# Adaptive normalisation, causal attention and a routed mixture of experts

A Trainium2 kernel in raw Bass, and a series of changes to it. Each change is traced through the code, then its result is given.

Attention runs as 32 steps, eight batches by four groups of four heads, and TensorE, ScalarE and VectorE each walk a `step(b, g)` of their own with an inner loop over k from 0 to 10. For step s = 4b + g, TensorE issues `nat` for step s + 2, `scores` for step s, and `values` products that accumulate four key blocks into `psO`; ScalarE turns scores into `probs` with `exps` and copies `psO` to `oT` in `keep_values`. VectorE reduces row maxima and, in `normalise`, divides the transposed result that `turn_values` put in `psM`. The bank `psM` serves many short jobs, and `take` makes each new TensorE owner wait for the semaphore by which the last reader released it. Everything between engines is ordered by counting semaphores such as `t_full`, `exp_done`, `pv_done`, `oT_ready`, `og_full` and `og_done`; the mixture-of-experts stages follow.

## The inputs

The reference program's inputs, by name, type and shape:

~~~text
L0_attn_x: float32 [8, 512, 128]
L0_attn_Wq: float32 [128, 128]
L0_attn_Wk: float32 [128, 128]
L0_attn_Wv: float32 [128, 128]
L0_attn_Wo: float32 [128, 128]
L0_attn_gamma: float32 [128]
L0_attn_beta: float32 [128]
L0_ffn_conf_w: float32 [8, 128]
L0_ffn_conf_b: float32 [8]
L0_ffn_gate_w: float32 [8, 512, 128]
L0_ffn_up_w: float32 [8, 512, 128]
L0_ffn_down_w: float32 [8, 128, 512]
L0_ffn_wealth: float32 [8]
L0_c: float32 [8, 128]
L0_wmod: float32 [128, 768]
~~~

## The kernel

This version passes the check below. Parts that the changes do not touch are left out, as marked.

~~~python
from contextlib import ExitStack
import concourse.bass as bass
from concourse import mybir
ALU = mybir.AluOpType
ACT = mybir.ActivationFunctionType
AX = mybir.AxisListType
F32 = mybir.dt.float32
BF16 = mybir.dt.bfloat16
I32 = mybir.dt.int32
P = 128
B = 8
S = 512
E = 128
H = 16
D = E // H
TB = S // P
G = 4
J = H // G
NT = B * TB
PARTS = 3
MPARTS = 2
KROWS = D * PARTS * PARTS
KALL = MPARTS + KROWS
TRIO = 3
KMASK = KALL + -(-P // TRIO)
SPAN = 50
FAINT = -24
PAT = 64
STEPS = B * G
SOFTMAX_SCALE = float(D) ** -0.5
EPS = 1e-5
BIG = -1.0e30
NAT = 11
UNITS = 10
NBANKS, TBANKS = 4, 2
CHUNKS = (0, 1, 3, 2)
NX = 8
FF = 512
FC = FF // P
REGION = B * S + P
ROW = 132
TOK = B * S
FTILES = (2 * TOK) // P + NX - 1
PAIR = 2 * TB
YROWS = 2 * TOK + 2 * NX * P + TB
XROWS = NX * REGION + NX * P
U = 6
TURNS = -(-FTILES // U)
LAST = FTILES - U * (TURNS - 1)
LINKS = 27
HEAD = 5
FULL_B = 5
# ... lines 53 to 64 left out
def exp_blocks(u):
    if u < J:
        return [(0, u, 0)]
    if u < 2 * J:
        return [(0, u - J, 1), (384, u - J, 3)]
    return [(0, 2 * (u - 2 * J), 2), (256, 2 * (u - 2 * J) + 1, 2)]
def probs_block(sb):
    return {0: (0, 512, J), 1: (512 * J, 512, 2 * J), 3: (512 * J + 384, 512, 2 * J), 2: (1024 * J, 256, UNITS)}[sb]
def freed_by(unit, units, banks):
    return banks if unit >= banks else units - max(u for u in range(units) if u % banks == unit) + unit
def adaln_attention_moe(nc, x, cT, wmod, wqT, wkT, wvT, woT, gamma, beta,
                        confT, conf_b, wealth, gateT, upT, downT, out):
    qd = nc.dram_tensor("q_parts_dram", [B * E, PARTS, PARTS, S], BF16, kind="Internal").ap()
    kd = nc.dram_tensor("k_parts_dram", [B * E, PARTS, PARTS, S], BF16, kind="Internal").ap()
    xd = nc.dram_tensor("dispatched", [XROWS, ROW], F32, kind="Internal").ap()
    yd = nc.dram_tensor("expert_out", [YROWS, E], F32, kind="Internal").ap()
    with ExitStack() as ctx:
        def sb(name, shape, dt=F32):
            return ctx.enter_context(nc.sbuf_tensor(name, shape, dt))
        sems = {}
        def sem(name):
            sems[name] = ctx.enter_context(nc.semaphore(name))
            return sems[name]
        psN = ctx.enter_context(nc.psum_tensor("psN", [P, NBANKS, 512], F32))
        psT = ctx.enter_context(nc.psum_tensor("psT", [P, TBANKS, 512], F32))
        psO = ctx.enter_context(nc.psum_tensor("psO", [P, 512], F32))
        psM = ctx.enter_context(nc.psum_tensor("psM", [P, 512], F32))
# ... lines 92 to 255 left out
        def carve(space, *shape):
            n = 1
            for d in shape:
                n *= d
            v = space[0][:, space[1]:space[1] + n]
            space[1] += n
            if len(shape) == 1:
                return v
            names = "abc"[:len(shape)]
            return v.rearrange("p (" + " ".join(names) + ") -> p " + " ".join(names),
                               **dict(zip(names, shape)))
        sg, hh = ([carve(space_p, FF) for _ in range(2)] for _ in range(2))
        ew = [carve(space_w, 2, FF) for _ in range(2)]
        xgT = [carve(space_p, P) for _ in range(2)]
        over_thr = passed_by[:, 0:NX * NT].rearrange("p (e i) -> p e i", e=NX)
        xg = [carve(space_k, ROW) for _ in range(U)]
        ysb = [carve(space_k, E) for _ in range(U)]
        padrows = carve(space_q, 2 * NX, ROW)
        rows_last = carve(space_k, TB, ROW)
        def h_bank(b):
            return psT[:, 0] if isinstance(b, int) and b == B - 2 else psM
        def rows_of(b):
            return rows_last if isinstance(b, int) and b == B - 1 else rows
        yp = [probs[:, b // 4, b % 4 * 2 * TB * E:(b % 4 + 1) * 2 * TB * E].rearrange("p (k n e) -> p k n e", k=2, n=TB)
              for b in range(B)]
        def slots_of(b):
            return slots_last if isinstance(b, int) and b == B - 1 else slots
        passed = {e: sem(f"passed_{e}") for e in ("sp", "pe", "dve", "pool")}
        def hold(name, eng, s, value):
            eng.wait_ge(s, value)
            if not isinstance(value, int):
                eng.sem_inc(passed[name], 1)
        def step_at(b, g, n):
            return b + (g + n) // G, (g + n) % G
        def has_earlier(b):
            return not (isinstance(b, int) and b == 0)
        def there(b, g, n):
            return not isinstance(b, int) or 0 <= G * b + g + n < STEPS
        def has_batch(b):
            return not isinstance(b, int) or 0 <= b < B
        EARLY = 4
        LATER = {0: 4, 1: 5, 2: 6, 4: 7}
        def all_steps(step):
            for s in range(STEPS):
                step(s // G, s % G)
        def pairs_in(eng, first):
            for u in range(U):
                eng.wait_ge(y_out[u], 16 * (TURNS if u < LAST else TURNS - 1))
            for b in range(first, B, 2):
                eng.dma_start(yp[b].rearrange("p k n e -> p (k n e)"),
# ... lines 306 to 309 left out
        def _(sp):
            def x_load(b):
                sp.dma_start(xall[:, b], x[b].rearrange("(n p) e -> p n e", p=P)).then_inc(x_in[b], 16)
            sp.dma_start(cs[:], cT).then_inc(c_in, 16)
            x_load(0)
            sp.dma_start(wm, wmod).then_inc(wm_in, 16)
            for dst, src in ((wq, wqT), (wk, wkT), (wv, wvT), (wo, woT)):
                sp.dma_start(dst[:], src).then_inc(w_in, 16)
            sp.dma_start(gam[:], gamma).then_inc(w_in, 16)
            sp.dma_start(bet[:], beta).then_inc(w_in, 16)
            x_load(1)
            sp.dma_start(conf_w[:], confT).then_inc(fc_in, 16)
            sp.dma_start(confb[:], conf_b).then_inc(fc_in, 16)
            sp.dma_start(wealth_bc[:], wealth.broadcast_to([P, NX])).then_inc(fc_in, 16)
            for b in range(2, B):
                x_load(b)
            def parts_out(b, parts, ready, dst):
                hold("sp", sp, ready, b + 1)
                for i in range(PARTS):
                    sp.dma_start(dst(bass.ds(b * E, E), i), parts[:]).then_inc(qk_out, 16)
            def q_out(b):
                parts_out(b, qparts, q_parts, lambda rows, i: qd[rows, :, i, :])
            def k_out(b):
                parts_out(b, kparts, k_parts, lambda rows, i: kd[rows, i, :, :])
            def stacks_in(b, g):
                sp.dma_start(qst[g][0:MPARTS].rearrange("p j (n t) -> p (j n) t", t=P),
                             zero_b[0:MPARTS].unsqueeze(1).broadcast_to([MPARTS, J * TB, P])).then_inc(st_in[g], 16)
                for dst, src in ((qst[g], qd), (kst[g], kd)):
                    sp.dma_start(dst[MPARTS:KALL], src[bass.ds(b * E + g * J * D, J * D)]
                                 .rearrange("(j d) a b t -> (d a b) j t", j=J)).then_inc(st_in[g], 16)
            def max_rows(b, g):
                hold("sp", sp, m_row, 4 * b + g + 1)
                for a in range(MPARTS):
                    sp.dma_start(qst[g][a:a + 1].rearrange("p j (n t) -> p (j n) t", t=P),
                                 mrow[a * J * TB:(a + 1) * J * TB, :]).then_inc(m_in[g], 16)
            def step(b, g):
                if there(b, g, -1) and there(b, g, 3):
                    if g == 1:
                        hold("sp", sp, qk_out, 96 * (b + 2))
                    hold("sp", sp, t_full, UNITS * (4 * b + g))
                    stacks_in(*step_at(b, g, 3))
                if there(b, g, 1):
                    max_rows(*step_at(b, g, 1))
                if g == 0 and has_batch(b + 1):
                    q_out(b + 1)
                    k_out(b + 1)
                if isinstance(b, int) and 1 <= G * b + g <= 6:
                    for i in (2 * (G * b + g - 1), 2 * (G * b + g - 1) + 1):
                        dst, src = ((gu_w[:, :, 0], gateT), (gu_w[:, :, 1], upT), (down_w, downT))[i // 4]
                        e = slice(i % 4 * (NX // 4), (i % 4 + 1) * (NX // 4))
                        sp.dma_start(dst[:, e], src[:, e]).then_inc(ew_in, 16)
            sp.wait_ge(ones_set, 1)
            sp.dma_start(kst_all[0:MPARTS].rearrange("p g j (n t) -> p (g j n) t", t=P),
                         ones_b[:].unsqueeze(1).broadcast_to([MPARTS, H * TB, P])).then_inc(ones_in, 16)
            sp.wait_ge(zeroed, 5)
            q_out(0)
            k_out(0)
            hold("sp", sp, qk_out, 96)
            for g in range(G):
                sp.wait_ge(qpat_set, g + 1)
                sp.wait_ge(kpat_set, g + 1)
                stacks_in(0, g)
            max_rows(0, 0)
            all_steps(step)
            def tile_in(i, u):
                j = U * i + u
                if not (isinstance(i, int) and i == 0):
                    hold("sp", sp, xgT_full, j - U + 1)
                    hold("sp", sp, dsc_chain, 5 * (j - U + 1))
                row = sp.value_load(tile_row_i[0:1, bass.ds(j, 1)], min_val=0, max_val=XROWS - P)
                sp.dma_start(xg[u], xd[bass.ds(row, P), :]).then_inc(xg_in[u], 16)
            def pads_out_of(e):
                if e == 0:
                    sp.wait_ge(dispatch_ready, 1)
                    sp.dma_start(xd[NX * REGION:XROWS, :].rearrange("(n p) c -> p n c", p=P), padrows[:, NX:, :]
                                 ).then_inc(pads_out, 16)
                    sp.wait_ge(dispatch_ready, 2)
# ... lines 387 to 410 left out
        def _(pe):
            bank = [None]
            def take(free=None):
                if bank[0] is not None:
                    pe.wait_ge(*bank[0])
                bank[0] = free
            def nat(b, g, k):
# ... lines 418 to 429 left out
            def scores(b, g, u):
# ... lines 431 to 441 left out
                mm.then_inc(t_full, 1)
            def values(b, g, c):
                if c == 0:
                    if g == 0:
                        pe.wait_ge(v_ready, b + 1)
                    if not (isinstance(b, int) and b == 0 and g == 0):
                        pe.wait_ge(oT_ready, 4 * b + g)
                blk = CHUNKS[c]
                base, stride, units = probs_block(blk)
                pe.wait_ge(exp_done, UNITS * (4 * b + g) + units)
                w = S - P * blk
                for j in range(J):
                    o = base + stride * j
                    mm = pe.matmul(psO[32 * j:32 * j + 32, blk * P:S], vaug[:, blk, g * J + j, :],
                                   probs[:, g % 2, o:o + w], start=(c == 0), stop=(c == TB - 1))
                mm.then_inc(pv_done, 1)
            def turn_values(b, g):
                take((og_done, 4 * b + g + 1))
                pe.wait_ge(oT_ready, 4 * b + g + 1)
                for n in range(TB):
                    mm = pe.transpose(psM[:, n * P:(n + 1) * P], oT[:, n * P:(n + 1) * P], identf[:])
                mm.then_inc(og_full, 1)
            def turn_max(b, g):
                take((m_row, 4 * b + g + 1))
                hold("pe", pe, m_parts, 4 * b + g + 1)
                pe.transpose(psM[:].bitcast(BF16)[0:MPARTS * J * TB, 0:P], mparts[:].rearrange("p a j n -> p (a j n)"),
                             identb[:]).then_inc(mT_full, 1)
            def turn_x(b):
                take((hT_ready, b + 1))
                pe.wait_ge(xn_ready, b + 1)
                for n in range(TB):
                    mm = pe.transpose(psM[:, n * P:(n + 1) * P], xn[:, n, :], identf[:])
                mm.then_inc(xT_full, 1)
            def project_q(b):
                take((q_r1, b + 1))
                pe.matmul(psM[:], wq[:], hT[:], start=True, stop=True).then_inc(q_full, 1)
            def project_k(b):
                take((k_r1, b + 1))
                pe.matmul(psM[:], wk[:], hT[:], start=True, stop=True).then_inc(k_full, 1)
            def project_v(b):
                take((v_tmp, b + 1))
                for n in range(TB):
                    mm = pe.matmul(psM[:, n * P:(n + 1) * P], hT[:, n * P:(n + 1) * P], wv[:], start=True, stop=True)
                mm.then_inc(v_full, 1)
            def turn_attn(b):
                take((lnT_ready, b + 1))
                pe.wait_ge(onn_ready, b + 1)
                for n in range(TB):
                    mm = pe.transpose(psM[:, n * P:(n + 1) * P], onn[:, n, :], identf[:])
                mm.then_inc(lnT_full, 1)
            def project_o(b):
                take((proj_ready, b + 1))
                for n in range(TB):
                    mm = pe.matmul(psM[:, n * P:(n + 1) * P], lnT[:, n * P:(n + 1) * P], wo[:], start=True, stop=True)
                mm.then_inc(wo_full, 1)
            def spread(b, bank):
                pe.matmul(bank, rowsel[:, b, :], mod8[:].rearrange("p i e -> p (i e)"),
                          start=True, stop=True).then_inc(bc_full, 1)
# ... lines 500 to 517 left out
            def rank(b):
                if h_bank(b) is psM:
                    take((r_chain, LINKS * b + 21))
                else:
                    pe.wait_ge(z_ready, b + 1)
                pe.wait_ge(taken_chain, 5 * b + 6)
                pe.matmul(h_bank(b)[:, 0:TB * NX], before_t[:], both[:].rearrange("p n e -> p (n e)"), start=True, stop=False)
                pe.matmul(h_bank(b)[:, 0:TB * NX], ones[:], taken[:, 0:TB].rearrange("p n e -> p (n e)"),
                          start=False, stop=True).then_inc(slot_full, 1)
            def count_head():
                take((head_counted, 1))
                pe.wait_ge(taken_chain, 5 * FULL_B + 1)
                pe.matmul(psM[:, 0:NX], ones[:], taken[:, TB], start=True, stop=True).then_inc(count_full, 1)
            def count_all():
                take()
                pe.wait_ge(taken_chain, 5 * B + 1)
                pe.matmul(psM[:, 0:NX], ones[:], taken[:, TB], start=True, stop=True).then_inc(count_full, 1)
            def step(b, g):
                for k in range(NAT):
                    if there(b, g, 2):
                        nat(*step_at(b, g, 2), k)
                    if k < UNITS:
                        scores(b, g, k)
                    if k == 1 and g == 2 and has_batch(b - 2):
                        rank(b - 2)
                    if k == 2 and g == 2 and has_batch(b - 1):
                        turn_attn(b - 1)
                    if k == (3 if g == 2 else 2) and there(b, g, -2):
                        turn_values(*step_at(b, g, -2))
                    if k == (5 if g == 2 else 4) and there(b, g, 1):
                        turn_max(*step_at(b, g, 1))
                    if k in (1, 3, 5) and there(b, g, -1):
                        values(*step_at(b, g, -1), (k + 1) // 2)
                    if k == 9:
                        values(b, g, 0)
                    if isinstance(b, int) and k == 9 and 4 * b + g in LATER:
                        take((bc_ready, LATER[4 * b + g] + 1))
                        spread(LATER[4 * b + g], psM[:])
                    if g == 3 and has_batch(b + 2):
                        if k == 8:
                            turn_x(b + 2)
                        if k == 10:
                            project_q(b + 2)
                    if g == 0 and has_batch(b - 2):
                        if k == 8:
                            turn_h(b - 2)
                        if k == 10:
                            experts(b - 2)
                    if has_batch(b + 1):
                        if g == 0 and k == 5:
                            project_k(b + 1)
# ... lines 569 to 591 left out
            for b in range(EARLY):
                if b >= TBANKS:
                    pe.wait_ge(bc_ready, b - TBANKS + 1)
                spread(b, psT[:, b % TBANKS])
            pe.wait_ge(ones_in, 16)
            for k in range(NAT):
                nat(0, 0, k)
            turn_max(0, 0)
            for k in range(NAT):
                nat(0, 1, k)
            pe.wait_ge(bc_ready, EARLY)
            turn_x(1)
            project_q(1)
            pe.wait_ge(fc_in, 48)
            pe.wait_ge(f_const, 2)
            all_steps(step)
            L = B - 1
            turn_values(L, 2)
            for c in range(1, TB):
                values(L, 3, c)
            def between(j):
                if j == 0:
                    turn_values(L, 3)
                if j == 3:
                    turn_attn(L)
                    turn_h(L - 1)
                if j == 4:
                    project_o(L)
                if j == 5:
                    experts(L - 1)
                if j == 9:
                    turn_h(L)
                if j == 10:
                    rank(L - 1)
                    experts(L)
                if j == 15:
                    rank(L)
                if j == 17:
                    count_all()
# ... lines 631 to 636 left out
            def gate_up(i, u):
# ... lines 638 to 642 left out
                for half, bank, full in ((0, psG, g_full), (1, psU, u_full)):
                    for c in range(FC):
                        mm = pe.matmul(bank[par][:, c * P:(c + 1) * P], ew[par][:, half, c * P:(c + 1) * P], xgT[par],
                                       start=True, stop=True)
                    mm.then_inc(full, 1)
            def down(i, u):
                j, par = U * i + u, u % 2
# ... lines 650 to 657 left out
            def at(i, u):
                return i + u // U, u % U
# ... lines 660 to 680 left out
        def _(act):
            act.wait_ge(c_in, 16)
            nc.scalar.activation(cse[:], cs[:], ACT.Exp, scale=-1.0).then_inc(c_exp, 1)
            def q_pattern(g):
                nc.scalar.activation(qst[g][PAT:P].rearrange("p j (n t) -> p (j n) t", t=P),
                                     qpat[PAT:P].unsqueeze(1).broadcast_to([P - PAT, J * TB, P]), ACT.Copy
                                     ).then_inc(qpat_set, 1)
            def h_norm(b, tiles=range(TB)):
                if 0 in tiles:
                    act.wait_ge(rsr_ready, b + 1)
                    if has_earlier(b):
                        act.wait_ge(h2_ready, b)
                for n in tiles:
# ... lines 694 to 706 left out
                    last.then_inc(xn_ready, 1)
            def o_norm(b, tiles=range(TB)):
                if 0 in tiles:
                    act.wait_ge(rso_ready, b + 1)
                    if has_earlier(b):
                        act.wait_ge(lnT_full, b)
                for n in tiles:
                    last = nc.scalar.activation(onn[:, n, :], on[:, n, :], ACT.Identity, scale=rstdO[:, n:n + 1],
                                                bias=shiftO[:, n:n + 1])
                if TB - 1 in tiles:
                    last.then_inc(onn_ready, 1)
            def shift_in(b):
                act.wait_ge(xT_full, b + 1)
                nc.scalar.activation(hT[:], psM[:], ACT.Identity, scale=modT[:, 1, bass.ds(b, 1)],
                                     bias=modT[:, 0, bass.ds(b, 1)]).then_inc(hT_ready, 1)
            def high(b, full, parts, done):
                act.wait_ge(full, b + 1)
                if not (isinstance(b, int) and b == 0):
                    act.wait_ge(qk_out, 96 * b)
                nc.scalar.activation(parts[:, 0, :], psM[:], ACT.Copy).then_inc(done, 1)
            def keep_v(b):
                act.wait_ge(v_full, b + 1)
                if not (isinstance(b, int) and b == 0):
                    act.wait_ge(v_ready, b)
                nc.scalar.activation(vtmp[:].rearrange("p n h d -> p (n h d)"), psM[:], ACT.Copy).then_inc(v_tmp, 1)
            def place_v(b):
                act.wait_ge(v_tmp, b + 1)
                if isinstance(b, int) and b == 0:
                    act.wait_ge(vaug_set, 2)
                else:
                    act.wait_ge(pv_done, 16 * b)
                nc.scalar.activation(vaug[:, :, :, 0:D], vtmp[:], ACT.Copy).then_inc(v_ready, 1)
            def keep_max(b, g):
                act.wait_ge(mT_full, 4 * b + g + 1)
                s = 4 * b + g
                if not (isinstance(b, int) and s == 0):
                    pb, pg = (b, g - 1) if g else (b - 1, G - 1)
                    act.wait_ge(m_in[pg], 16 * MPARTS * (pb + 1))
                nc.scalar.activation(mrow[:], psM[:].bitcast(BF16)[0:MPARTS * J * TB, 0:P], ACT.Copy).then_inc(m_row, 1)
            def exps(b, g, u):
                act.wait_ge(t_full, UNITS * (4 * b + g) + u + 1)
                if u == 0 and not (isinstance(b, int) and 4 * b + g < 2):
                    act.wait_ge(pv_done, 16 * b + 4 * g - 4)
                nc.scalar.activation(probs[:, g % 2, 512 * u:512 * (u + 1)], psT[:, u % TBANKS, :], ACT.Exp,
                                     scale=SOFTMAX_SCALE).then_inc(exp_done, 1)
            def keep_values(b, g):
                act.wait_ge(pv_done, 16 * b + 4 * g + 4)
                if not (isinstance(b, int) and 4 * b + g < 1):
                    act.wait_ge(og_full, 4 * b + g)
                nc.scalar.activation(oT[:], psO[:], ACT.Copy).then_inc(oT_ready, 1)
            def keep_attn(b):
                act.wait_ge(lnT_full, b + 1)
                nc.scalar.activation(lnT[:], psM[:], ACT.Identity, scale=gam[:, 0:1], bias=bet[:, 0:1]
                                     ).then_inc(lnT_ready, 1)
            def keep_spread(b, bank):
                act.wait_ge(bc_full, b + 1)
                nc.scalar.activation(modbc[:, b].rearrange("p i e -> p (i e)"), bank, ACT.Copy).then_inc(bc_ready, 1)
            def keep_h(b):
                act.wait_ge(h2T_full, b + 1)
                if has_earlier(b):
                    act.wait_ge(z_full, b)
                nc.scalar.activation(h2T[:], h_bank(b)[:], ACT.Copy).then_inc(h2T_ready, 1)
            def keep_z(b):
                act.wait_ge(z_full, b + 1)
                if has_earlier(b):
                    act.wait_ge(r_chain, LINKS * (b - 1) + 1 if isinstance(b, int) else LINKS * b)
                nc.scalar.activation(en[:].rearrange("p n e -> p (n e)"), h_bank(b)[:, 0:TB * NX], ACT.Exp, scale=-1.0
                                     ).then_inc(z_ready, 1)
            def exp_bids(b):
                act.wait_ge(r_chain, LINKS * b + 16)
                nc.scalar.activation(edbid[:], dbid[:], ACT.Exp).then_inc(ed_ready, 1)
            def step(b, g):
                for k in range(NAT):
                    if g == 0 and k == 0 and has_batch(b + 1) and not (isinstance(b, int) and b == 0):
                        high(b + 1, q_full, qparts, q_hi)
                    if g == 3 and k == 8 and has_batch(b + 2):
                        shift_in(b + 2)
                    if k < UNITS:
                        exps(b, g, k)
                    if isinstance(b, int) and k == 9 and 4 * b + g in LATER:
                        keep_spread(LATER[4 * b + g], psM[:])
                    if k == 6 and there(b, g, -1):
                        keep_values(*step_at(b, g, -1))
                    if g == 0 and k == 7 and has_earlier(b):
                        place_v(b)
                    if k == (5 if g == 2 else 4) and there(b, g, 1):
                        keep_max(*step_at(b, g, 1))
                    if g == 1 and k >= 7 and has_batch(b - 1):
                        o_norm(b - 1, (k - 7,))
                    if g == 3 and k in (9, 10) and has_batch(b - 1):
                        h_norm(b - 1, (k - 9,))
                    if g == 0 and k in (1, 2) and has_batch(b - 2):
                        h_norm(b - 2, (k + 1,))
                    if g == 0 and has_batch(b - 2):
                        if k == 8:
                            keep_h(b - 2)
                        if k == 10:
                            keep_z(b - 2)
                    if g == 1 and k == 10 and has_batch(b - 2):
                        exp_bids(b - 2)
                    if has_batch(b + 1):
                        if g == 0 and k == 5:
                            high(b + 1, k_full, kparts, k_hi)
                        if g == 1 and k == 6:
                            keep_v(b + 1)
# ... lines 812 to 819 left out
            shift_in(0)
            high(0, q_full, qparts, q_hi)
            high(0, k_full, kparts, k_hi)
            for g in range(2, G):
                q_pattern(g)
# ... lines 825 to 834 left out
            L = B - 1
            def between(j):
                if j == 2:
                    o_norm(L)
                if j == 3:
                    keep_attn(L)
                    keep_h(L - 1)
                if j == 6:
                    keep_z(L - 1)
                if j == 7:
                    h_norm(L)
                if j == 9:
                    keep_h(L)
                if j == 10:
                    exp_bids(L - 1)
                    keep_z(L)
                if j == 14:
                    exp_bids(L)
            def keep_weights(i, u):
# ... lines 854 to 857 left out
                nc.scalar.activation(ew[par][:].rearrange("p k f -> p (k f)"),
                                     gu_w[:, bass.ds(e, 1)].rearrange("p o k f -> p (o k f)"), ACT.Copy).then_inc(ew_ready, 1)
            def silu(i, u):
                j, par = U * i + u, u % 2
# ... lines 862 to 865 left out
            def at(i, u):
                return i + u // U, u % U
            def turn(i, last=False):
                for u in range(LAST if last else U):
                    if not (last and u == LAST - 1):
                        keep_weights(*at(i, u + 1))
                    silu(i, u)
# ... lines 873 to 894 left out
        def _(dve):
            V = nc.vector
            def k_pattern(g):
                V.tensor_copy(kst[g][PAT:P].rearrange("p j (n t) -> p (j n) t", t=P),
                              kpat[PAT:P].unsqueeze(1).broadcast_to([P - PAT, J * TB, P])).then_inc(kpat_set, 1)
            dve.wait_ge(c_exp, 1)
            nc.vector.tensor_scalar_add(cse[:], cse[:], 1.0).then_inc(c_chain, 1)
# ... lines 902 to 905 left out
            def stats(src, s6, chain, tiles):
                for n in tiles:
                    V.bn_stats(s6[:, n, :], src[:, n, :]).then_inc(chain, 1)
            def mean_var(s6, m2, chain, b, used):
# ... lines 910 to 912 left out
                for n in range(TB):
                    V.bn_aggr(m2[:, n, :], s6[:, n, :]).then_inc(chain, 1)
            def norm(src, m2, rs, dst, done, tiles):
                for n in tiles:
                    last = V.tensor_scalar(dst[:, n, :], src[:, n, :], m2(n), rs(n), ALU.subtract, ALU.mult)
                if TB - 1 in tiles:
                    last.then_inc(done, 1)
            def x_stats(b):
                dve.wait_ge(x_in[b], 16)
# ... lines 922 to 925 left out
            def x_norm(b, tiles=range(TB)):
                if 0 in tiles and has_earlier(b):
                    hold("dve", dve, xT_full, b)
                norm(xall[:, b], lambda n: mv[:, bass.ds(b, 1), n, 0], lambda n: rstd[:, bass.ds(b, 1), n],
                     xn, xn_ready, tiles)
            def max_high(b, g):
                s = 4 * b + g
                hold("dve", dve, nat_done, NAT * (4 * b + g + 1))
                if not (isinstance(b, int) and s == 0):
                    hold("dve", dve, mT_full, s)
                nc.vector.tensor_reduce(mparts[:, 0], negm[:, g % 2].unsqueeze(3), axis=AX.X, op=ALU.max).then_inc(m_chain, 1)
            def max_low(b, g):
                hold("dve", dve, m_chain, 4 * b + g + 1)
                nc.vector.tensor_tensor(mparts[:, 1], negm[:, g % 2], mparts[:, 0], ALU.subtract).then_inc(m_parts, 1)
            def middle(b, res, parts, r1, mid):
                hold("dve", dve, r1, b + 1)
                nc.vector.tensor_copy(parts[:, 1, :], res[:]).then_inc(mid, 1)
            def residue(b, hi, parts, res, done, split):
                dve.wait_ge(hi, b + 1)
                if not (isinstance(b, int) and b == 0):
                    dve.wait_ge(split, b)
                nc.vector.tensor_tensor(res[:], psM[:], parts[:, 0, :], ALU.subtract).then_inc(done, 1)
            def maxima(b, g, k):
                dve.wait_ge(nat_full, NAT * (4 * b + g) + k + 1)
# ... lines 950 to 954 left out
                src = psN[:, k % NBANKS, 0:w * len(blocks)].rearrange("p (h s) -> p h s", s=w)
                nc.vector.tensor_reduce(dst, src, axis=AX.X, op=ALU.max, negate=True).then_inc(nat_done, 1)
            def normalise(b, g):
                dve.wait_ge(og_full, 4 * b + g + 1)
                v = psM[:].rearrange("p (n j c) -> p n j c", n=TB, j=J)
                nc.vector.reciprocal(rec[:], v[:, :, :, D]).then_inc(og_rec, 1)
                dve.wait_ge(og_rec, 4 * b + g + 1)
                if g == 0 and has_earlier(b):
                    hold("dve", dve, onn_ready, b)
                nc.vector.tensor_tensor(on[:, :, g * J * D:(g + 1) * J * D].rearrange("p n (j d) -> p n j d", j=J),
                                        v[:, :, :, 0:D], rec[:].unsqueeze(3).broadcast_to([P, TB, J, D]),
                                        ALU.mult).then_inc(og_done, 1)
            def gate_out(b):
# ... lines 968 to 970 left out
                nc.vector.tensor_tensor(proj[:], psM[:].rearrange("p (n e) -> p n e", n=TB),
                                        modbc[:, b, 0:1, :].broadcast_to([P, TB, E]), ALU.mult).then_inc(proj_ready, 1)
            def h_stats(b, tiles):
                hold("dve", dve, x1_ready, b + 1)
                stats(xall[:, b], st2, sr_chain, tiles)
            def over(ap, shape):
                return ap.unsqueeze(2).broadcast_to(shape)
            grid = [P, TB, NX]
            def route(b, i):
                def done(n):
                    hold("dve", dve, r_chain, LINKS * b + n)
                def last(ins):
                    ins.then_inc(r_chain, 1)
# ... lines 984 to 1049 left out
            def step(b, g):
                for k in range(NAT):
                    if isinstance(b, int) and (b, k) == (0, 5) and g < 2:
                        x_stats(6 + g)
                    if has_batch(b - 2):
# ... lines 1055 to 1060 left out
                        if g == 2 and k == 3:
                            route(b - 2, 24)
                            route(b - 2, 25)
                    if there(b, g, 2):
                        maxima(*step_at(b, g, 2), k)
                    if has_batch(b - 2):
                        if g == 1 and k <= 8:
                            route(b - 2, 2 * k + 1)
                        if g == 2 and k == 1:
                            route(b - 2, 19)
                            route(b - 2, 20)
                        if g == 2 and k == 2:
                            route(b - 2, 22)
                            route(b - 2, 23)
                        if g == 2 and k == 3:
                            route(b - 2, 26)
                    if k == 0 and there(b, g, 1):
                        max_high(*step_at(b, g, 1))
                    if k == 1 and there(b, g, 1):
                        max_low(*step_at(b, g, 1))
                    if k == (3 if g == 2 else 2) and there(b, g, -2):
                        normalise(*step_at(b, g, -2))
                    if g == 3 and has_batch(b - 1):
                        if k == 3:
                            h_stats(b - 1, (0, 1))
                        if k == 4:
                            h_stats(b - 1, (2, 3))
                        if k == 5:
                            mean_var(st2, mv2, sr_chain, b - 1, rsr_ready)
                    if g == 0 and has_batch(b + 1):
                        if k == 0 and has_earlier(b):
                            residue(b + 1, q_hi, qparts, qres, q_r1, q_parts)
                        if k == 2 and has_earlier(b):
                            middle(b + 1, qres, qparts, q_r1, q_mid)
                        if k == 6:
                            residue(b + 1, k_hi, kparts, kres, k_r1, k_parts)
                        if k == 7:
                            middle(b + 1, kres, kparts, k_r1, k_mid)
                    if has_batch(b - 1):
                        if g == 1:
# ... lines 1101 to 1128 left out
            def link(ins):
                ins.then_inc(f_chain, 1)
                links[0] += 1
                dve.wait_ge(f_chain, links[0])
            def tiles_of(n):
                link(V.tensor_tensor(over_thr, over(counts[:], [P, NX, NT]), thr[:].unsqueeze(1).broadcast_to([P, NX, NT]),
                                     ALU.is_gt))
                link(V.tensor_reduce(n[:], over_thr, axis=AX.X, op=ALU.add))
# ... lines 1137 to 1142 left out
            def head_shares():
                own = nhead[:, 0:NX]
                link(V.tensor_tensor(own, nfull[:], cums[1][:, 4:], ALU.subtract))
                link(V.tensor_scalar(own, own, float(N1), 0.0, ALU.add, ALU.max))
                link(V.tensor_tensor(own, own, nfull[:], ALU.min))
# ... lines 1148 to 1223 left out
            L = B - 1
# ... lines 1225 to 1305 left out
            def weigh(i, u):
                j = U * i + u
                dve.wait_ge(y_full, j + 1)
                dve.wait_ge(dsc_chain, 5 * j + 5)
                V.tensor_scalar(ysb[u], psY, dsc[u][:, 3:4], None, ALU.mult).then_inc(y_ready, 1)
            def at(i, u):
                return i + u // U, u % U
# ... lines 1313 to 1340 left out
        def _(pool):
# ... lines 1342 to 1352 left out
            gp.memset(ones_b[:], 1.0).then_inc(ones_set, 1)
            def pattern(t, fills, done):
                off = KALL - PAT
                for i, fill in enumerate(fills):
                    gp.affine_select(out=t[PAT:P], in_=t[PAT:P], compare_op=ALU.not_equal, fill=fill, base=TRIO * off - i,
                                     pattern=[[1, P]], channel_multiplier=-TRIO).then_inc(pat_chain, 1)
                    pool.wait_ge(pat_chain, done + i + 1)
            pool.wait_ge(ident_ready, 2)
            gp.memset(qpat[PAT:P], 0.0).then_inc(pat_chain, 1)
# ... lines 1362 to 1370 left out
            gp.nop().then_inc(pat_ready, 1)
            def inv_std(m2, ve, rs, chain, ready):
                gp.tensor_scalar(ve, m2, EPS, None, ALU.add).then_inc(chain[0], 1)
                hold("pool", pool, *chain)
                n = neghalf[:, 0] if len(ve.shape) == 2 else neghalf[:, 0:ve.shape[1]]
                gp.tensor_tensor(rs, ve, n, ALU.pow).then_inc(ready, 1)
            def x_inv(batches, n):
                pool.wait_ge(st_chain, 8 * batches.stop)
                inv_std(mv[:, batches, :, 1], vare[:, batches], rstd[:, batches], (rs_chain, n), rs_ready)
            def x_shift(batches):
                gp.tensor_scalar(shiftX[:, batches], mv[:, batches, :, 0], -1.0, None, ALU.mult).then_inc(sx_chain, 1)
                pool.wait_ge(rs_ready, 3)
                pool.wait_ge(sx_chain, 1)
                gp.tensor_tensor(shiftX[:, batches], shiftX[:, batches], rstd[:, batches], ALU.mult).then_inc(sx_ready, 1)
            def inv_shift(m2, ve, rs, sh, src_chain, used, chain, ready, b):
                hold("pool", pool, src_chain, 8 * b + 8)
                if has_earlier(b):
# ... lines 1388 to 1390 left out
                hold("pool", pool, chain, 3 * b + 3)
                gp.tensor_tensor(sh[:], sh[:], rs[:], ALU.mult).then_inc(ready, 1)
            def o_inv(b):
                inv_shift(mvO, vareO, rstdO, shiftO, so_chain, onn_ready, rso_chain, rso_ready, b)
            def h_inv(b):
                inv_shift(mv2, vare2, rstd2, shift2, sr_chain, xr_ready, rsr_chain, rsr_ready, b)
            def low(b, res, parts, mid, done):
                hold("pool", pool, mid, b + 1)
                gp.tensor_tensor(parts[:, 2, :], res[:], parts[:, 1, :], ALU.subtract).then_inc(done, 1)
            def add_attn(b):
                hold("pool", pool, proj_ready, b + 1)
                gp.tensor_tensor(xall[:, b], xall[:, b], proj[:], ALU.add).then_inc(x1_ready, 1)
            def h_scale(b):
                hold("pool", pool, xr_ready, b + 1)
                gp.tensor_tensor(xn2[:], xn2[:], modbc[:, b, 2:3, :].broadcast_to([P, TB, E]), ALU.mult).then_inc(h2_chain, 1)
            def h_shift(b):
                hold("pool", pool, h2_chain, b + 1)
                if has_earlier(b) and rows_of(b) is rows:
                    hold("pool", pool, dispatched, 16 * 2 * TB * b)
                gp.tensor_tensor(rows_of(b)[:, :, 0:E], xn2[:], modbc[:, b, 1:2, :].broadcast_to([P, TB, E]), ALU.add).then_inc(h2_ready, 1)
            def count(b):
                if has_earlier(b):
# ... lines 1413 to 1421 left out
            def scatter(b, i):
                n, k = divmod(i, 2)
                hold("pool", pool, r_chain, LINKS * (b + 1))
                gp.indirect_dma_start(xd[:, :], bass.IndirectOffsetOnAxis(ap=slots_of(b)[:, k, n:n + 1], axis=0),
                                      rows_of(b)[:, n, :], None).then_inc(dispatched, 16)
            def scatter_step(b, g, c):
                if g in (2, 3) and has_batch(b - 2):
                    pool.wait_ge(exp_done, UNITS * (4 * b + g) + probs_block(CHUNKS[c])[2])
                    scatter(b - 2, TB * (g - 2) + c)
# ... lines 1431 to 1478 left out
            L = B - 1
# ... lines 1480 to 1496 left out
            def send(i, u):
                hold("pool", pool, y_ready, U * i + u + 1)
                gp.indirect_dma_start(yd[:, :], bass.IndirectOffsetOnAxis(ap=dest[u][:, 0:1], axis=0),
                                      ysb[u], None).then_inc(y_out[u], 16)
# ... lines 1501 to 1511 left out
def kernel(**inputs):
# ... lines 1513 to 1536 left out
    for name, v in arrays.items():
        v = np.ascontiguousarray(v)
        feed["in_" + name] = v
        args.append(nc.dram_tensor("in_" + name, v.shape, mb.dt.from_np(v.dtype), kind="ExternalInput").ap())
    out = nc.dram_tensor("out_0", (B, S, E), mb.dt.float32, kind="ExternalOutput").ap()
# ... lines 1542 to 1545 left out
~~~

## The check

Each version is built for the chip and then run in the instruction-level simulator with its race detector on. The run must end, and the outputs must be finite and agree with the reference within bounds. A version can fail by a data race (a PSUM bank conflict among them), a semaphore race, a deadlock, NaN or inf, wrong values, a read of memory that it has not written, or a refusal by the build. The simulator fills memory that was never written with NaN and refuses most reads of bytes that still belong to an earlier tile.

## Change 1, to the kernel above

~~~diff
--- before.py
+++ after.py
@@ -542,14 +542,16 @@
                         rank(b - 2)
                     if k == 2 and g == 2 and has_batch(b - 1):
                         turn_attn(b - 1)
-                    if k == (3 if g == 2 else 2) and there(b, g, -2):
+                    if k == 3 and there(b, g, -2):
                         turn_values(*step_at(b, g, -2))
                     if k == (5 if g == 2 else 4) and there(b, g, 1):
                         turn_max(*step_at(b, g, 1))
-                    if k in (1, 3, 5) and there(b, g, -1):
-                        values(*step_at(b, g, -1), (k + 1) // 2)
-                    if k == 9:
+                    if k == 3 and there(b, g, -1):
+                        values(*step_at(b, g, -1), 2)
+                        values(*step_at(b, g, -1), 3)
+                    if k == 10:
                         values(b, g, 0)
+                        values(b, g, 1)
                     if isinstance(b, int) and k == 9 and 4 * b + g in LATER:
                         take((bc_ready, LATER[4 * b + g] + 1))
                         spread(LATER[4 * b + g], psM[:])
@@ -607,7 +609,7 @@
             all_steps(step)
             L = B - 1
             turn_values(L, 2)
-            for c in range(1, TB):
+            for c in range(2, TB):
                 values(L, 3, c)
             def between(j):
                 if j == 0:
@@ -785,9 +787,9 @@
                         exps(b, g, k)
                     if isinstance(b, int) and k == 9 and 4 * b + g in LATER:
                         keep_spread(LATER[4 * b + g], psM[:])
-                    if k == 6 and there(b, g, -1):
+                    if k == 4 and there(b, g, -1):
                         keep_values(*step_at(b, g, -1))
-                    if g == 0 and k == 7 and has_earlier(b):
+                    if g == 0 and k == 5 and has_earlier(b):
                         place_v(b)
                     if k == (5 if g == 2 else 4) and there(b, g, 1):
                         keep_max(*step_at(b, g, 1))
~~~

The change pairs values chunks 0 and 1 at k == 10 and 2 and 3 at k == 3, moves turn_values to k == 3, and moves keep_values and place_v earlier, leaving normalise in place. Two things are to be checked: whether TensorE reaches turn_values while VectorE waits for og_full at k == 2, and whether every chunk is accumulated into psO once before keep_values reads it.

Let s = 4b + g. For g other than 2, VectorE stands at k == 2 in `normalise` of step s - 2 until `og_full` is s - 1. TensorE comes to `turn_values` at k == 3 behind units 0 to 3 of `nat` and `scores`. `freed_by(3, 11, 4)` is 7, so `nat` unit 3 reuses the bank of unit 7 of step s + 1, which VectorE reduced a step earlier; `scores` unit 3 reuses the bank `exps` unit 1 reads. At g == 0, where batch b + 1 exists, `psM` comes from `project_q` through `q_r1`, raised by `residue` at VectorE's k == 0, ahead of `normalise`. `oT_ready` s - 1 comes from ScalarE's step s - 1. TensorE therefore arrives and frees VectorE. At g == 2 both lines stand at k == 3.

Chunks 0 and 1 of a step go out at k == 10, chunks 2 and 3 at k == 3 of the next, and `range(2, TB)` closes step 31: four `pv_done` each. `keep_values` awaits 4s behind `exps` unit 4, whose scores TensorE issues after that pair. Chunk 0, the one with `start`, waits for `oT_ready` s.

Verdict: it passes the check.

Result: the version passed the check.

## Change 2, on top of change 1

~~~diff
--- before.py
+++ after.py
@@ -542,11 +542,11 @@
                         rank(b - 2)
                     if k == 2 and g == 2 and has_batch(b - 1):
                         turn_attn(b - 1)
-                    if k == 3 and there(b, g, -2):
+                    if k == (3 if g == 2 else 2) and there(b, g, -2):
                         turn_values(*step_at(b, g, -2))
                     if k == (5 if g == 2 else 4) and there(b, g, 1):
                         turn_max(*step_at(b, g, 1))
-                    if k == 3 and there(b, g, -1):
+                    if k == (3 if g == 2 else 2) and there(b, g, -1):
                         values(*step_at(b, g, -1), 2)
                         values(*step_at(b, g, -1), 3)
                     if k == 10:
@@ -787,9 +787,9 @@
                         exps(b, g, k)
                     if isinstance(b, int) and k == 9 and 4 * b + g in LATER:
                         keep_spread(LATER[4 * b + g], psM[:])
-                    if k == 4 and there(b, g, -1):
+                    if k == 6 and there(b, g, -1):
                         keep_values(*step_at(b, g, -1))
-                    if g == 0 and k == 5 and has_earlier(b):
+                    if g == 0 and k == 7 and has_earlier(b):
                         place_v(b)
                     if k == (5 if g == 2 else 4) and there(b, g, 1):
                         keep_max(*step_at(b, g, 1))
~~~

The change issues turn_values and values chunks 2 and 3 at k == 2 except where g == 2, and returns keep_values and place_v to k == 6 and k == 7. Two things are to be checked: whether oT_ready from keep_values at k == 6 arrives for chunk 0 at k == 10 without a cycle of waits, and whether turn_values can take psM at k == 2.

With s = 4b + g, chunk 0 at k == 10 waits for `oT_ready` s, raised by `keep_values` of step s - 1 at ScalarE's k == 6. That call needs `pv_done` 4s and `og_full` s - 1. TensorE issues chunks 2 and 3 of step s - 1, and `turn_values` of step s - 2, at k == 2, or 3 when g == 2. Both stand ahead of `scores` unit 6, whose `t_full` ScalarE awaits in `exps` just before `keep_values`. Neither count needs TensorE beyond k == 3. At g == 0 chunk 0 also awaits `v_ready`, for b above 0 from `place_v` at k == 7, whose `pv_done` 16b equals the 4s already met. No circle forms.

At k == 2 `turn_values` needs the last owner's release of `psM`. At g == 0 that owner is `project_q` where batch b + 1 exists, released by `residue` at VectorE's k == 0, which waits on ScalarE's `high` at k == 0. `turn_max` of the step before is released by `keep_max` in that step, and every other take of `psM` keeps the order of the kernel above, whose `turn_values` stands at the same k. The other wait of `turn_values`, `oT_ready` s - 1, is met in ScalarE's step s - 1. `normalise`, at the same k, then receives `og_full`.

Verdict: it passes the check.

Result: the version passed the check.

## Change 3, on top of change 1

~~~diff
--- before.py
+++ after.py
@@ -542,11 +542,11 @@
                         rank(b - 2)
                     if k == 2 and g == 2 and has_batch(b - 1):
                         turn_attn(b - 1)
-                    if k == 3 and there(b, g, -2):
+                    if k == (3 if g == 2 else 2) and there(b, g, -2):
                         turn_values(*step_at(b, g, -2))
                     if k == (5 if g == 2 else 4) and there(b, g, 1):
                         turn_max(*step_at(b, g, 1))
-                    if k == 3 and there(b, g, -1):
+                    if k == (3 if g == 2 else 2) and there(b, g, -1):
                         values(*step_at(b, g, -1), 2)
                         values(*step_at(b, g, -1), 3)
                     if k == 10:
@@ -609,7 +609,7 @@
             all_steps(step)
             L = B - 1
             turn_values(L, 2)
-            for c in range(2, TB):
+            for c in range(1, TB):
                 values(L, 3, c)
             def between(j):
                 if j == 0:
~~~

The change issues turn_values and values chunks 2 and 3 at k == 2 except where g == 2, and starts TensorE's closing values loop at chunk 1. Two things are to be checked: whether each chunk of step (L, 3) is added into psO exactly once, and whether pv_done reaches the count keep_values awaits only after the last matmul into psO.

Step (L, 3) is s = 31. Inside `step`, k == 10 issues `values(b, g, 0)` and `values(b, g, 1)` for it. The closing loop now runs c = 1, 2, 3, so chunk 1 is multiplied into `psO` twice. Only c == 0 carries `start`, so the repeat accumulates and columns 128 to 511 are wrong. That is one fault.

Steps 0 to 30 bring `pv_done` to 124 and the k == 10 pair to 126. The loop then takes it to 127, 128 and 129. `keep_values` for (L, 3), whose `oT_ready` `turn_values(L, 3)` needs, waits for 16·7 + 4·3 + 4 = 128 and for `og_full` 31, which `turn_values(L, 2)` supplies ahead of the loop. Chunk c == 2 meets 128 while c == 3, block 2, still has to write `psO` columns 256 to 511. Its matmuls wait only for `exp_done`, so no line orders them against ScalarE's read of `psO[:]`. The Trainium skill (PSUM — Partial Sum Buffer) makes two engines on one bank and quadrant a collision. This race is met before any doubled sum reaches the outputs.

Verdict: it fails with a data race.

Result: the version failed with a data race.

~~~text
PsumBankConflict: PSUM bank conflict (core 0): Activation READ(psO) and the earlier PE WRITE(psO) both use PSUM bank 6, partitions 0-31, and nothing orders them: the earlier instruction is PE instruction #2675 and engine Activation is only synchronized with PE instructions through #2674. Two engines may not access one 2048-byte PSUM bank within the same 32-partition quadrant at the same time, reads included and whether or not their bytes overlap (here partitions 0-31 on PE and 0-127 on Activation): the bank is one single-ported RAM per partition and the hardware does not arbitrate. On trn2 the NEFF runs to completion and NRT reports TRAINIUM_NC_ERROR_TYPE_PSUM_COLLISION (NRT_EXEC_COMPLETED_WITH_ERR, code 1004), a colliding read can return corrupted data and a colliding Activation or DVE write is mostly dropped; measured for every pairing of a PE write, an Activation read or write and a DVE read or write in one block, clean across quadrants and across banks. Order the two with a semaphore wait, or put them on different banks. (neuron-cc's scheduler fences such pairs, in a pass concourse does not run; Tile serializes the accesses to each PSUM bank.)
[cut]
~~~

## Change 4, on top of change 2

~~~diff
--- before.py
+++ after.py
@@ -546,7 +546,7 @@
                         turn_values(*step_at(b, g, -2))
                     if k == (5 if g == 2 else 4) and there(b, g, 1):
                         turn_max(*step_at(b, g, 1))
-                    if k == (3 if g == 2 else 2) and there(b, g, -1):
+                    if k == 3 and there(b, g, -1):
                         values(*step_at(b, g, -1), 2)
                         values(*step_at(b, g, -1), 3)
                     if k == 10:
~~~

The change moves values chunks 2 and 3 of the previous step to k == 3 for every g, leaving turn_values, normalise and keep_values where they are. Two things are to be checked: whether TensorE can issue both chunks at k == 3 before ScalarE's pv_done wait in keep_values at k == 6, and whether the later pv_done still releases probs in time for exps.

With s = 4b + g, chunks 2 and 3 of step s - 1 now follow `scores` unit 3 at k == 3. That unit reuses the `psT` bank read by `exps` unit 1. The chunks, blocks 3 and 2, wait for `exp_done` 10(s - 1) + 8 and 10(s - 1) + 10, all from ScalarE's previous step. ScalarE comes to `keep_values` at k == 6 behind `exps` unit 6, which awaits the `t_full` of `scores` unit 6. TensorE issues that unit after k == 3, so both chunks are already on its queue and bring `pv_done` to the awaited 4s. `og_full` s - 1 comes from `turn_values` at k == 2 or 3, also ahead.

`probs` has two halves chosen by `g % 2`. `exps` of step s writes one while the pair at k == 3 reads the other, that of step s - 1. The half of step s - 1 is next written by step s + 1, whose `exps` unit 0 waits for `16 * b + 4 * g - 4` at its own b and g, which is 4s. The pair supplies that count at k == 3 of step s, and nothing in front of it needs `exps` of step s + 1. The half is released before it is rewritten.

Verdict: it passes the check.

Result: the version passed the check.
